# A change to a kernel

A Trainium2 kernel in raw Bass. Each change is traced through the code before it is run; then its result is given, and at the end why.

## The inputs

The reference program's inputs, by name, type and shape:

~~~text
L0_attn_x: float32 [2, 4096, 512]
L0_attn_Wk: float32 [512, 512]
L0_attn_Wr: float32 [512, 512]
L0_attn_Wo: float32 [512, 512]
L0_attn_time_decay: float32 [512]
L0_attn_time_first: float32 [512]
L0_ffn_gamma1: float32 [512]
L0_ffn_Wq: float32 [512, 512]
L0_ffn_bq: float32 [512]
L0_ffn_Wdown: float32 [512, 64]
L0_ffn_bdown: float32 [64]
L0_ffn_Wup: float32 [64, 1024]
L0_ffn_bup: float32 [1024]
L0_ffn_Wo: float32 [512, 512]
L0_ffn_bo: float32 [512]
L0_ffn_gamma2: float32 [512]
L0_ffn_Wg: float32 [512, 8]
L0_ffn_bg: float32 [8]
L0_ffn_We: float32 [8, 512, 512]
~~~

## The kernel

This version passes the check below. Parts that the changes do not touch are left out, as marked.

~~~python
from contextlib import ExitStack
import numpy as np
import concourse.bass as bass
from concourse import mybir
P = 128
B, L, C = 2, 4096, 512
T = 256
SUB = T // P
NT = B * L // T
CB = C // P
H, HD = 16, 32
LAT = 64
E = 8
G = 32
NJ = T // G
HF = CB // 2
F = H // CB
XS = 2048.0
NEG_INF = -1e38
ZMAX = 87.0
LN_EPS, RMS_EPS = 1e-5, 1e-6
SCAN_ROWS = 3 * HD + NJ
ALU = mybir.AluOpType
ACT = mybir.ActivationFunctionType
AX = mybir.AxisListType.X
F32, F16, I32 = mybir.dt.float32, mybir.dt.float16, mybir.dt.int32
RMAX = bass.bass_isa.ReduceOp.max
class Tile:
    def __init__(self, n, par, chunk):
        self.n, self.par, self.chunk = n, par, chunk
    def back(self, d):
        if isinstance(self.n, int) and self.n < d:
            return None
        return Tile(self.n - d, (self.par - d) % 2, None)
class Steps:
    def __init__(self, sem, unit=1, **counts):
        self.sem, self.unit, self.first, self.total = sem, unit, {}, 0
        for step, count in counts.items():
            self.first[step] = (self.total, count)
            self.total += count
    def done(self, tile, step, k=-1):
        first, count = self.first[step]
        assert k < count
        k = k % count
        return self.sem, tile.n * (self.total * self.unit) + (first + k + 1) * self.unit
BIG = ["k", "r", "o1", "q", "o2"] + [f"e{e}" for e in range(E)]
FIRST = ["k", "r", "o1", "q", "o2", "d", "g", "u"]
TURNED = ("k", "r", "o1")
IX = {name: n for n, name in enumerate(FIRST)}
BQ, BD, BU = 8, 9, 10
O_, C_, Q_, K_ = 8, 9, 10, 11
E0 = 12
IX |= {f"e{e}": E0 + e for e in range(E)}
NW = E0 + E
GAMMA_OF = {"q": 0, "d": 0, "g": 1} | {f"e{e}": 1 for e in range(E)}
SPLITS = [(name, b) for name in BIG[:5] for b in range(CB)] + [("d", b) for b in range(CB)] \
    + [("g", b) for b in range(CB)] + [("u", 0)] + [(name, b) for name in BIG[5:] for b in range(CB)]
def splits_in(i, k):
    if i == 0:
        small = {12: SPLITS[20:24], 13: SPLITS[24:28], 14: SPLITS[28:29]}
        return SPLITS[8 + k:9 + k] if k < 12 else small.get(k, [])
    return SPLITS[29 + 2 * k:31 + 2 * k]
def split_done(name, b=-1):
    return max(n for n, (x, c) in enumerate(SPLITS) if x == name and (b < 0 or c == b)) + 1
ATT_USES = ([("T", 0), ("T", 1), ("D", 0), ("Q", 0), ("Q", 1), ("K", 0), ("K", 1), ("V", 0), ("V", 1),
             ] + [("M", k) for k in range(8)] + [("S", 0)]
            + [x for k in range(7) for x in (("S", k + 1), ("PV", k))] + [("PV", 7)]
            + [("O", 0), ("O", 1), ("T2", 0), ("T2", 1), ("G", 0)])
ATT_RING = 4
ATT_BANK = {use: n % ATT_RING for n, use in enumerate(ATT_USES)}
def att_before(use):
    n = ATT_USES.index(use)
    for m in range(n - 1, -1, -1):
        if ATT_BANK[ATT_USES[m]] == ATT_BANK[use]:
            return ATT_USES[m], False
    for m in range(len(ATT_USES) - 1, -1, -1):
        if ATT_BANK[ATT_USES[m]] == ATT_BANK[use]:
            return ATT_USES[m], True
ORDER = [
    ("moe_acc", 0), ("att_stats", 0), ("moe_gate", 0), ("mix_turn", 0), ("att_norm", 0), ("moe", 0),
    ("moe", 1), ("att_rest", 0), ("att_turn", 0), ("mix_k", 0), ("att_latent", 0), ("att_q", 0),
    ("att_up", 0), ("mix_v", 0), ("mix_decay", 0), ("moe", 2), ("mix_exp", 0),
    ("mix_sum", 0), ("att_vt", 0), ("moe", 3), ("mix_rec", 0), ("mix_rec", 1), ("mix_scan", 0), ("moe", 4),
    ("att_max", 0), ("att_max", 1), ("moe", 5), ("att_max", 2), ("att_max", 3), ("att_m", 0), ("mix_num", 0),
    ("moe", 6), ("mix_gate", 0), ("moe", 7), ("mix_split", 0), ("mix_decay", 1), ("att_scores", 0),
    ("att_scores", 1), ("moe", 8), ("mix_exp", 1), ("att_probs", 0), ("att_scores", 2), ("att_probs", 1),
    ("mix_sum", 1), ("mix_rec", 2), ("pre_load", 0), ("att_scores", 3), ("moe", 9), ("att_probs", 2),
    ("att_scores", 4), ("att_probs", 3), ("att_scores", 5), ("moe", 10), ("att_probs", 4), ("mix_rec", 3),
    ("att_scores", 6), ("mix_scan", 1), ("att_probs", 5), ("att_scores", 7), ("moe", 11), ("att_probs", 6),
    ("att_probs", 7), ("att_back", 0), ("moe", 12), ("moe", 13), ("mix_num", 1), ("mix_gate", 1),
    ("att_project", 0), ("att_square", 0), ("att_norm2", 0), ("pre_stats", 0), ("mix_split", 1), ("moe", 14),
    ("moe", 15), ("att_turn2", 0), ("moe_store", 0), ("pre_norm", 0), ("mix_project", 0), ("att_gate", 0),
]
def build(nc, x, wk, wr, wo1, decay, first, gamma1, wq, bq, wdown, bdown, wup, bup, wo2, bo, gamma2,
          wg, bg, we, ident_in, kmask_in, qmask_in, out):
    with ExitStack() as ctx:
        def sb(name, shape, dt=F32):
            return ctx.enter_context(nc.sbuf_tensor(name, shape, dt))
        def sem(name):
            return ctx.enter_context(nc.semaphore(name))
        ctx.enter_context(nc.allow_non_contiguous_dma(reason="short columns of constants"))
        bank = [ctx.enter_context(nc.psum_tensor(f"bank{n}", [P, 512], F32)) for n in range(8)]
        moe_bank, mix_bank, att_bank = bank[0:2], bank[2:4], bank[4:8]
        w16 = {name: sb(f"w_{name}", [P, 2, CB, C], F16) for name in BIG}
        w16["d"] = sb("w_d", [P, 2, CB, 2 * LAT], F16)
        w16["g"] = sb("w_g", [P, 2, CB, E], F16)
        w16["u"] = sb("w_u", [P, 2, 2 * C], F16)
        ident = sb("ident", [P, P])
        wcol, ucol = sb("wcol", [P, CB]), sb("ucol", [P, CB])
        gam = sb("gam", [P, 2, CB])
        bqcol, bkcol, bvcol, bdcol = sb("bqcol", [P, CB]), sb("bkcol", [P, CB]), sb("bvcol", [P, CB]), sb("bdcol", [P, 1])
        bqs, bks, bds = sb("bqs", [P, CB]), sb("bks", [P, CB]), sb("bds", [P, 1])
        bo_row, bg_row = sb("bo_row", [P, C]), sb("bg_row", [P, SUB, E])
        mx = sb("mx", [P, NW, CB])
        bound, pw2, inv = sb("bound", [P, NW + 4]), sb("pw2", [P, NW]), sb("inv", [P, NW])
        scl = sb("scl", [P, NW, CB])
        col = sb("col", [P, 24])
        ee = sb("ee", [P, SUB, E])
        half4 = sb("half4", [P, 2, SUB])
        half = half4[:, 0, :]
        eps_ln, eps_rms, idle = sb("eps_ln", [P, SUB]), sb("eps_rms", [P, SUB]), sb("idle", [P, 1])
        ones4 = sb("ones4", [P, CB])
        names = ["k", "v", "o", "o_hi", "c", "q", "kk", "vv", "soft", "ot_hi", "x2", "g", "t0", "t1", "t2", "t3", "t4"]
        colof = {name: col[:, n:n + 1] for n, name in enumerate(names)}
        xk = sb("xk", [P, 1024])
        xk_rows = xk[:, :].rearrange("p (s c) -> p s c", s=SUB)
        k32 = xk[:, :].rearrange("p (b t) -> p b t", b=CB)
        v32 = sb("v32", [P, CB, T])
        xo16 = sb("xo16", [P, 2, CB, T], F16)
        wkv = sb("wkv", [P, 3, HF, T + 1])
        e1, e2, ev, zz = (sb(n, [P, HF, T]) for n in ("e1", "e2", "ev", "zz"))
        carry = [sb(f"carry{b}", [P, 3, CB]) for b in range(B)]
        st1, mv1 = sb("st1", [P, SUB, 6]), sb("mv1", [P, SUB, 2])
        ve1, rs1, nb1 = sb("ve1", [P, SUB]), sb("rs1", [P, SUB]), sb("nb1", [P, SUB])
        x1 = [sb(f"x1_{n}", [P, SUB, C]) for n in range(2)]
        x2 = sb("x2", [P, SUB, C])
        hrow = sb("hrow", [P, SUB * C])
        h_rows = hrow[:, :].rearrange("p (s c) -> p s c", s=SUB)
        on = hrow[:, :].rearrange("p (g d) -> p g d", d=HD)
        ht = sb("ht", [P, 1024])
        ht16 = ht[:, :].bitcast(F16).rearrange("p (l b t) -> p l b t", l=2, b=CB)
        ot32 = ht[:, :].rearrange("p (b t) -> p b t", b=CB)
        c32, c16 = sb("c32", [P, T]), sb("c16", [P, T], F16)
        t32 = sb("t32", [P, 2, T])
        qo16 = sb("qo16", [P, 2, CB, T], F16)
        k16 = sb("k16", [P, 2, CB, T], F16)
        va32 = ht[:, :].rearrange("p (g b j) -> p g b j", g=G, b=CB)
        vp = sb("vp", [P, G, HD + 1])
        qs, ks = sb("qs", [P, G, F, CB * NJ], F16), sb("ks", [P, G, F, CB * NJ], F16)
        pr = sb("pr", [P, 2, 4 * P])
        mcol, mturn, m16 = sb("mcol", [P, G]), sb("mturn", [P, CB * NJ]), sb("m16", [P, 2, CB * NJ], F16)
        rden = sb("rden", [P, G])
        st2, mv2 = sb("st2", [P, SUB, 6]), sb("mv2", [P, SUB, 2])
        var2, rs2, nb2 = sb("var2", [P, 2, SUB]), sb("rs2", [P, 2, SUB]), sb("nb2", [P, 2, SUB])
        ve3, rs3 = sb("ve3", [P, SUB]), sb("rs3", [P, SUB])
        msq = sb("msq", [P, SUB])
        gl, gmx, gsum = sb("gl", [P, SUB, E]), sb("gmx", [P, SUB]), sb("gsum", [P, SUB])
        gates = sb("gates", [P, SUB, E])
        h2t = sb("h2t", [P, 2, CB, T], F16)
        acc = sb("acc", [P, SUB, C])
        def grouped(split16, half_):
            return split16[:, half_, :, :].rearrange("p b t -> p (b t)").rearrange("p (g b j) -> p g b j", g=G, b=CB)
        def as_f32(flat):
            return flat.bitcast(F32).rearrange("p (b c) -> p b c", c=C)
        home = {"k": [as_f32(qs[:, :, :, :].rearrange("p g f x -> p (g f x)"))],
                "r": [as_f32(ks[:, :, :, :].rearrange("p g f x -> p (g f x)"))]}
        for name, after in zip(BIG[2:], BIG[3:]):
            home[name] = [as_f32(w16[after][:, :, :, :].rearrange("p l b c -> p (l b c)"))]
        home[BIG[-1]] = [as_f32(h2t[:, :, :, :].rearrange("p l b t -> p (l b t)")), acc[:, :, :]]
        d32 = hrow[:, 0:512].rearrange("p (b c) -> p b c", b=CB)
        g32 = hrow[:, 512:512 + CB * E].rearrange("p (b c) -> p b c", b=CB)
        u32 = x2[:, :, :].rearrange("p s c -> p (s c)")
        def f32_block(name, b):
            if name in ("d", "g"):
                return (d32 if name == "d" else g32)[:, b, :]
            if name == "u":
                return u32
            parts = home[name]
            size = CB // len(parts)
            return parts[b // size][:, b % size, :]
        def w16_block(name, half_, b):
            return w16["u"][:, half_, :] if name == "u" else w16[name][:, half_, b, :]
        def turned(n):
            return bank[n % 2][:, :]
        const_in, smalls_in = sem("const_in"), sem("smalls_in")
        weight_in = {name: sem(f"weight_in_{name}") for name in BIG}
        masks_in = sem("masks_in")
        set_dve, set_act, set_pool = sem("set_dve"), sem("set_act"), sem("set_pool")
        hi_done, lo_done, turn_done = sem("hi_done"), sem("lo_done"), sem("turn_done")
        x_in = Steps(sem("x_in"), 16, x=1)
        res_in = Steps(sem("res_in"), 16, x=1)
        stack_in = Steps(sem("stack_in"), 16, qk=24)
        m_in = Steps(sem("m_in"), 16, m=2 * F)
        stored = Steps(sem("stored"), 16, out=1)
        mix_pe = Steps(sem("mix_pe"), T=2, K=2, V=2, O=2)
        mix_act = Steps(sem("mix_act"), x_hi=2, k=2, v=2, r_0=1, e1_0=2, e2_0=1, th_0=1, o_hi_0=1,
                        r_1=1, e1_1=2, e2_1=1, th_1=1, o_hi_1=1)
        wkv_steps = ("carry", 1), ("pp", 2), ("z", 2), ("zc", 1), ("b", 2), ("rec", 2), ("ev", 1), ("a", 2), ("keep", 1), ("bv", 1), \
            ("num", 1), ("frac", 1), ("y", 1), ("gated", 1), ("o_lo", 1)
        wkv_pool = ("d1", 1), ("d2", 1), ("den", 1)
        pre_dve = Steps(sem("pre_dve"), stats=2, idle=1, aggr=2, shift=1)
        pre_act = Steps(sem("pre_act"), norm=2)
        pre_pool = Steps(sem("pre_pool"), eps=1, rstd=1)
        mix_dve = Steps(sem("mix_dve"), x_lo=2,
                        **{f"{s}_{h}": c for h in (0, 1) for s, c in wkv_steps}, x1=2)
        mix_pool = Steps(sem("mix_pool"), **{f"{s}_{h}": c for h in (0, 1) for s, c in wkv_pool})
        att_pe = Steps(sem("att_pe"), **{f"{n}{k}": 1 for n, k in ATT_USES})
        att_act = Steps(sem("att_act"), h=2, xn=2, h_hi=2, c=2, q=8, k=8, v=4, ex=8, ot_hi=2, sq=2,
                        h2=2, h2_hi=2)
        att_dve = Steps(sem("att_dve"), stats=2, idle=1, aggr=2, var=2, shift=2, h_lo=2, c_lo=1,
                        vt=1, smax=8, m_turn=1, m_hi=1, m_lo=1, norm=16, ot=1, ot_lo=2, x2=2, h2_lo=2)
        gate_dve = Steps(sem("gate_dve"), gl=1, gmax=1, gsub=1, gsum=1, grec=1, gmul=1, gates=1)
        gate_act = Steps(sem("gate_act"), ge=1)
        att_pool = Steps(sem("att_pool"), rstd=1, xb=2, q_lo=4, k_lo=4, rms=2)
        acc_pool = Steps(sem("acc_pool"), acc=2)
        moe_pe = Steps(sem("moe_pe"), u=2 * E)
        moe_dve = Steps(sem("moe_dve"), u=2 * E)
        def mix_reader(use, k):
            return {"T": (mix_dve, "x_lo", k), "K": (mix_act, "k", k), "V": (mix_act, "v", k),
                    "O": (mix_dve, "x1", k)}[use]
        def att_reader(use, k):
            return {"T": (att_dve, "h_lo", k), "D": (att_act, "c", 0), "Q": (att_act, "q", 4 * k + 2),
                    "K": (att_act, "k", 4 * k + 2), "V": (att_act, "v", 2 * k + 1),
                    "M": (att_dve, "smax", k), "S": (att_act, "ex", k), "PV": (att_dve, "norm", 2 * k + 1),
                    "O": (att_dve, "x2", k), "T2": (att_dve, "h2_lo", k),
                    "G": (gate_dve, "gl", 0)}[use]
        def pipeline(eng, steps, split=None, between=None):
            def iteration(i, par, chunk):
                flat = isinstance(i, int)
                tiles = {}
                if not flat or i + 1 < NT:
                    tiles["pre"] = Tile(i + 1, 1 - par, chunk + par)
                if not flat or i < NT:
                    tiles["mix"] = Tile(i, par, chunk)
                if not flat or 1 <= i <= NT:
                    tiles["att"] = Tile(i - 1, 1 - par, None)
                if not flat or 2 <= i:
                    tiles["moe"] = Tile(i - 2, par, chunk - 1)
                for name, k in ORDER:
                    stage_name = name.split("_")[0]
                    if split and name == "moe" and flat and i < 2:
                        split(i, k)
                    if name in steps and stage_name in tiles:
                        steps[name](tiles[stage_name], k)
            for name, k in ORDER:
                if name in steps and name.startswith("pre"):
                    steps[name](Tile(0, 0, 0), k)
            if between:
                between()
            for i in range(4):
                iteration(i, i % 2, i // 2)
            with eng.Fori(0, (NT - 6) // 2) as pair:
                for par in range(2):
                    iteration(pair * 2 + (4 + par), par, pair + 2)
            for i in range(NT - 2, NT + 2):
                iteration(i, i % 2, i // 2)
        weight_dram = {"k": wk, "r": wr, "o1": wo1, "q": wq, "o2": wo2}
        weight_dram |= {f"e{e}": we[e] for e in range(E)}
        block = ctx.enter_context(nc.Block())
        def rows(dram, tile):
            view = dram[tile.par].rearrange("(n s p) c -> n p s c", s=SUB, p=P)
            if isinstance(tile.chunk, int):
                return view[tile.chunk]
            return view[bass.ds(tile.chunk, 1)].rearrange("n p s c -> (n p) s c")
        @block.sync
        def _(sp):
            def load_weight(name):
                view = weight_dram[name].rearrange("(b p) c -> p b c", p=P)
                b = 0
                for part in home[name]:
                    sp.dma_start(part, view[:, b:b + part.shape[1], :]).then_inc(weight_in[name], 16)
                    b += part.shape[1]
            for name in FIRST[:5]:
                load_weight(name)
            sp.dma_start(ident[:, :], ident_in).then_inc(const_in, 16)
            for tile_, dram in ((wcol, decay), (ucol, first), (gam[:, 0, :], gamma1), (gam[:, 1, :], gamma2), (bqcol, bq)):
                sp.dma_start(tile_[:, :], dram.rearrange("(b p) -> p b", p=P)).then_inc(const_in, 16)
            bup_v = bup.rearrange("(b f k d) -> k f d b", f=4, k=2, d=HD)
            for f in range(4):
                sp.dma_start(bkcol[f * HD:(f + 1) * HD, :], bup_v[0, f]).then_inc(const_in, 16)
                sp.dma_start(bvcol[f * HD:(f + 1) * HD, :], bup_v[1, f]).then_inc(const_in, 16)
            for n in range(2):
                sp.dma_start(bdcol[n * LAT:(n + 1) * LAT, :], bdown.rearrange("(p a) -> p a", a=1)).then_inc(const_in, 16)
            sp.dma_start(bo_row[:, :], bo.partition_broadcast(P)).then_inc(const_in, 16)
            for s in range(SUB):
                sp.dma_start(bg_row[:, s, :], bg.partition_broadcast(P)).then_inc(const_in, 16)
            for n in range(2):
                sp.dma_start(d32[:, :, n * LAT:(n + 1) * LAT], wdown.rearrange("(b p) c -> p b c", p=P)).then_inc(smalls_in, 16)
                for k in range(2):
                    sp.dma_start(u32[n * LAT:(n + 1) * LAT, k * C:(k + 1) * C].rearrange("p (g d) -> p g d", g=H),
                                 wup.rearrange("l (g k d) -> k l g d", g=H, k=2)[k]).then_inc(smalls_in, 16)
            sp.dma_start(g32, wg.rearrange("(b p) c -> p b c", p=P)).then_inc(smalls_in, 16)
            def rest():
                for e in range(E):
                    load_weight(f"e{e}")
                sp.wait_ge(lo_done, split_done("r"))
                sp.dma_start(ks[3 * HD:SCAN_ROWS + 2, :, :, :], kmask_in.rearrange("a (g f x) -> a g f x", f=F, g=G)).then_inc(masks_in, 16)
                sp.dma_start(qs[3 * HD:SCAN_ROWS, :, :, :], qmask_in.rearrange("a (g f x) -> a g f x", f=F, g=G)).then_inc(masks_in, 16)
            def pre_load(t, _):
                if t.back(1):
                    sp.wait_ge(*mix_dve.done(t.back(1), "z_1"))
                    sp.wait_ge(*mix_pool.done(t.back(1), "d2_1"))
                sp.dma_start(xk_rows, rows(x, t)).then_inc(x_in.sem, 16)
            def mix_k(t, _):
                if t.back(2):
                    sp.wait_ge(*acc_pool.done(t.back(2), "acc"))
                sp.dma_start(x1[t.par][:, :, :], rows(x, t)).then_inc(res_in.sem, 16)
            def att_up(t, _):
                for src, dst, name, first in ((qo16, qs, "q", (0, 1)), (k16, ks, "k", (0, 2))):
                    rest = 3 - sum(first)
                    for f in range(4):
                        for n in first:
                            if f == 0 and n == 0:
                                sp.wait_ge(*att_act.done(t, name))
                            sp.dma_start(dst[n * HD:(n + 1) * HD, :, f, :],
                                         grouped(src, 0)[f * HD:(f + 1) * HD].rearrange("p g b j -> p g (b j)")).then_inc(stack_in.sem, 16)
                    sp.wait_ge(*att_pool.done(t, f"{name}_lo"))
                    for f in range(4):
                        sp.dma_start(dst[rest * HD:(rest + 1) * HD, :, f, :],
                                     grouped(src, 1)[f * HD:(f + 1) * HD].rearrange("p g b j -> p g (b j)")).then_inc(stack_in.sem, 16)
            def att_m(t, _):
                for l, step in enumerate(("m_hi", "m_lo")):
                    sp.wait_ge(*att_dve.done(t, step))
                    for f in range(F):
                        sp.dma_start(qs[SCAN_ROWS + l:SCAN_ROWS + l + 1, :, f, :], m16[f * G:(f + 1) * G, l, :]).then_inc(m_in.sem, 16)
            def moe_store(t, _):
                sp.wait_ge(*moe_dve.done(t, "u"))
                sp.dma_start(rows(out, t), acc[:, :, :]).then_inc(stored.sem, 16)
            pipeline(sp, {"pre_load": pre_load, "mix_k": mix_k, "att_up": att_up, "att_m": att_m,
                          "moe_store": moe_store}, between=rest)
            sp.wait_ge(*stored.done(Tile(NT - 1, 1, 0), "out"))
        @block.gpsimd
        def _(pool):
            pool.memset(half4[:, :, :], -0.5).then_inc(set_pool, 1)
            pool.memset(eps_ln[:, :], LN_EPS).then_inc(set_pool, 1)
            pool.memset(eps_rms[:, :], RMS_EPS).then_inc(set_pool, 1)
            pool.wait_ge(set_dve, MAXES)
            pool.partition_all_reduce(bound[:, 0:E0], bound[:, 0:E0], P, RMAX).then_inc(set_pool, 1)
            def split(i, k):
                if (i, k) == (0, 15):
                    pool.wait_ge(set_dve, EXPERT_MAXES)
                    pool.partition_all_reduce(bound[:, E0:NW], bound[:, E0:NW], P, RMAX).then_inc(set_pool, 1)
            def pre_stats(t, _):
                pool.wait_ge(*pre_dve.done(t, "aggr"))
                nc.gpsimd.tensor_tensor(ve1[:, :], mv1[:, :, 1], eps_ln[:, :], ALU.add).then_inc(pre_pool.sem, 1)
                pool.wait_ge(*pre_pool.done(t, "eps"))
                nc.gpsimd.tensor_tensor(rs1[:, :], ve1[:, :], half, ALU.pow).then_inc(pre_pool.sem, 1)
            def mix_decay(t, h):
                pool.wait_ge(*mix_dve.done(t, f"pp_{h}"))
                nc.gpsimd.tensor_tensor(e1[:, :, :], wkv[:, 0, :, 0:T], wkv[:, 0, :, 1:T + 1], ALU.subtract).then_inc(mix_pool.sem, 1)
                nc.gpsimd.tensor_tensor(e2[:, :, :], k32[:, HF * h:HF * h + HF, :], wkv[:, 0, :, 1:T + 1], ALU.subtract)\
                    .then_inc(mix_pool.sem, 1)
            def mix_sum(t, h):
                pool.wait_ge(*mix_dve.done(t, f"b_{h}"))
                pool.wait_ge(*mix_act.done(t, f"r_{h}"))
                nc.gpsimd.tensor_tensor(zz[:, :, :], wkv[:, 2, :, 0:T], zz[:, :, :], ALU.add).then_inc(mix_pool.sem, 1)
            def att_stats(t, _):
                pool.wait_ge(*att_dve.done(t, "var"))
                nc.gpsimd.tensor_tensor(rs2[:, :, :], var2[:, :, :], half4[:, :, :], ALU.pow).then_inc(att_pool.sem, 1)
            def att_rest(t, _):
                for s in range(SUB):
                    pool.wait_ge(*att_act.done(t, "xn", s))
                    nc.gpsimd.tensor_tensor(x2[:, s, :], x2[:, s, :], bo_row[:, :], ALU.add).then_inc(att_pool.sem, 1)
            def lo_half(t, step, dst):
                for b in range(CB):
                    pool.wait_ge(*att_act.done(t, step, 2 * b + 1))
                    nc.gpsimd.tensor_tensor(grouped(dst, 1)[:, :, b, :], t32[:, b % 2, :].rearrange("p (g j) -> p g j", g=G),
                                            grouped(dst, 0)[:, :, b, :], ALU.subtract).then_inc(att_pool.sem, 1)
            def att_q(t, _):
                lo_half(t, "q", qo16)
            def att_up(t, _):
                lo_half(t, "k", k16)
            def att_square(t, _):
                pool.wait_ge(*att_act.done(t, "sq"))
                nc.gpsimd.tensor_tensor(ve3[:, :], msq[:, :], eps_rms[:, :], ALU.add).then_inc(att_pool.sem, 1)
                pool.wait_ge(*att_pool.done(t, "rms", 0))
                nc.gpsimd.tensor_tensor(rs3[:, :], ve3[:, :], half, ALU.pow).then_inc(att_pool.sem, 1)
            def moe_acc(t, _):
                if t.back(1):
                    pool.wait_ge(*stored.done(t.back(1), "out"))
                else:
                    pool.wait_ge(lo_done, len(SPLITS))
                for s in range(SUB):
                    nc.gpsimd.tensor_tensor(acc[:, s, :], x1[t.par][:, s, :], x2[:, s, :], ALU.add).then_inc(acc_pool.sem, 1)
            pipeline(pool, {"pre_stats": pre_stats, "mix_decay": mix_decay, "mix_sum": mix_sum, "att_stats": att_stats,
                            "att_rest": att_rest, "att_q": att_q, "att_up": att_up, "att_square": att_square,
                            "moe_acc": moe_acc}, split)
        @block.scalar
        def _(act):
            act.wait_ge(const_in, 16 * CONSTS)
            nc.scalar.activation(wcol[:, :], wcol[:, :], ACT.Exp).then_inc(set_act, 1)
            def split_block(n):
                name, b = SPLITS[n]
                if name in BIG:
                    act.wait_ge(weight_in[name], 16 * len(home[name]))
                    before = BIG.index(name) - 1
                    if before >= 2 and b == 0:
                        act.wait_ge(lo_done, split_done(BIG[before]))
                if name in TURNED:
                    act.wait_ge(turn_done, n + 1)
                nc.scalar.activation(w16_block(name, 0, b), turned(n) if name in TURNED else f32_block(name, b), ACT.Copy,
                                     scale=scl[:, IX[name], b:b + 1]).then_inc(hi_done, 1)
            def split(i, k):
                for name, b in splits_in(i, k):
                    if (name, b) == ("e0", 0):
                        act.wait_ge(set_dve, SET_DVE)
                    split_block(SPLITS.index((name, b)))
            act.wait_ge(set_dve, SCALES)
            for n in range(2 * CB):
                split_block(n)
            def pre_norm(t, _):
                act.wait_ge(*pre_dve.done(t, "shift"))
                for s in range(SUB):
                    nc.scalar.activation(xk_rows[:, s, :], xk_rows[:, s, :], ACT.Identity, bias=nb1[:, s:s + 1], scale=rs1[:, s:s + 1])\
                        .then_inc(pre_act.sem, 1)
            def mix_turn(t, _):
                for b in range(2):
                    act.wait_ge(*mix_pe.done(t, "T", b))
                    if b == 0 and t.back(1):
                        act.wait_ge(*mix_pe.done(t.back(1), "O"))
                    nc.scalar.activation(xo16[:, 0, 2 * b:2 * b + 2, :], mix_bank[b][:, :], ACT.Copy, scale=XS)\
                        .then_inc(mix_act.sem, 1)
            def mix_k(t, _):
                for b in range(2):
                    act.wait_ge(*mix_pe.done(t, "K", b))
                    nc.scalar.activation(k32[:, 2 * b:2 * b + 2, :], mix_bank[b][:, :], ACT.Copy, scale=colof["k"])\
                        .then_inc(mix_act.sem, 1)
            def mix_v(t, _):
                for b in range(2):
                    act.wait_ge(*mix_pe.done(t, "V", b))
                    nc.scalar.activation(v32[:, 2 * b:2 * b + 2, :], mix_bank[b][:, :], ACT.Copy, scale=colof["v"])\
                        .then_inc(mix_act.sem, 1)
# ... lines 433 to 441 left out
            def mix_num(t, h):
                act.wait_ge(*mix_dve.done(t, f"a_{h}"))
                nc.scalar.activation(e1[:, :, :], v32[:, HF * h:HF * h + HF, :], ACT.Tanh, scale=0.5).then_inc(mix_act.sem, 1)
            def mix_split(t, h):
                act.wait_ge(*mix_dve.done(t, f"gated_{h}"))
                nc.scalar.activation(xo16[:, 0, HF * h:HF * h + HF, :], e2[:, :, :], ACT.Copy, scale=colof["o_hi"])\
                    .then_inc(mix_act.sem, 1)
            def att_norm(t, _):
                act.wait_ge(*att_dve.done(t, "shift"))
                if t.back(1):
                    act.wait_ge(*att_pe.done(t.back(1), "T21"))
                for s in range(SUB):
                    nc.scalar.activation(h_rows[:, s, :], x1[t.par][:, s, :], ACT.Identity, bias=nb2[:, 1, s:s + 1], scale=rs2[:, 1, s:s + 1])\
                        .then_inc(att_act.sem, 1)
            def att_rest(t, _):
                if t.back(1):
                    act.wait_ge(*acc_pool.done(t.back(1), "acc"))
                for s in range(SUB):
                    nc.scalar.activation(x2[:, s, :], x1[t.par][:, s, :], ACT.Identity, bias=nb2[:, 0, s:s + 1], scale=rs2[:, 0, s:s + 1])\
                        .then_inc(att_act.sem, 1)
            def att_turn(t, _):
                for b in range(2):
                    act.wait_ge(*att_pe.done(t, f"T{b}"))
                    nc.scalar.activation(ht16[:, 0, 2 * b:2 * b + 2, :], att_bank[ATT_BANK["T", b]][:, :], ACT.Copy, scale=XS)\
                        .then_inc(att_act.sem, 1)
            def att_latent(t, _):
                act.wait_ge(*att_pe.done(t, "D0"))
                nc.scalar.activation(c32[:, :], att_bank[ATT_BANK["D", 0]][:, 0:T], ACT.Identity, bias=bds[:, 0:1], scale=colof["c"])\
                    .then_inc(att_act.sem, 1)
                act.wait_ge(*att_act.done(t, "c", 0))
                nc.scalar.activation(c16[:, :], c32[:, :], ACT.Copy).then_inc(att_act.sem, 1)
            def att_q(t, _):
                heads(t, "Q", "q", qo16, colof["q"], bqs, "q_lo", None)
            def heads(t, use, step, dst, scale, bias, lo, before):
                for b in range(CB):
                    act.wait_ge(*att_pe.done(t, f"{use}{b // 2}"))
                    if b >= 2:
                        act.wait_ge(*att_pool.done(t, lo, b - 2))
                    elif before:
                        act.wait_ge(*att_pool.done(t, before, b + 2))
                    nc.scalar.activation(t32[:, b % 2, :], att_bank[ATT_BANK[use, b // 2]][:, (b % 2) * T:(b % 2) * T + T],
                                         ACT.Identity, bias=bias[:, b:b + 1], scale=scale).then_inc(att_act.sem, 1)
# ... lines 484 to 486 left out
            def att_up(t, _):
                heads(t, "K", "k", k16, colof["kk"], bks, "k_lo", "q_lo")
                if t.back(1):
                    act.wait_ge(*att_dve.done(t.back(1), "ot_lo"))
# ... lines 491 to 495 left out
            def att_scores(t, k):
                act.wait_ge(*att_pe.done(t, f"S{k}"))
                if k >= 2:
                    act.wait_ge(*att_pe.done(t, f"PV{k - 2}"))
                nc.scalar.activation(pr[:, k % 2, :], att_bank[ATT_BANK["S", k]][:, :], ACT.Exp, scale=colof["soft"])\
                    .then_inc(att_act.sem, 1)
            def att_back(t, _):
                act.wait_ge(*att_dve.done(t, "ot"))
                for h in range(2):
                    nc.scalar.activation(qo16[:, 0, HF * h:HF * h + HF, :], ot32[:, HF * h:HF * h + HF, :], ACT.Copy, scale=colof["ot_hi"])\
                        .then_inc(att_act.sem, 1)
            def att_square(t, _):
                for s in range(SUB):
                    act.wait_ge(*att_dve.done(t, "x2", s))
                    nc.scalar.activation(h_rows[:, s, :], x2[:, s, :], ACT.Square, scale=float(C) ** -0.5,
                                         accum_out=msq[:, s:s + 1]).then_inc(att_act.sem, 1)
            def att_norm2(t, _):
                act.wait_ge(*att_pool.done(t, "rms"))
                for s in range(SUB):
                    nc.scalar.activation(h_rows[:, s, :], x2[:, s, :], ACT.Copy, scale=rs3[:, s:s + 1]).then_inc(att_act.sem, 1)
# ... lines 516 to 524 left out
            def moe_gate(t, _):
                act.wait_ge(*gate_dve.done(t, "gsub"))
                nc.scalar.activation(gl[:, :, :], gl[:, :, :], ACT.Exp).then_inc(gate_act.sem, 1)
            pipeline(act, {"pre_norm": pre_norm, "att_norm": att_norm, "att_rest": att_rest, "att_norm2": att_norm2, "mix_turn": mix_turn, "mix_k": mix_k, "mix_v": mix_v, "mix_exp": mix_exp,
                           "mix_num": mix_num, "mix_split": mix_split, "att_turn": att_turn,
                           "att_latent": att_latent, "att_q": att_q, "att_up": att_up,
                           "att_scores": att_scores, "att_back": att_back, "att_square": att_square,
                           "att_turn2": att_turn2, "moe_gate": moe_gate}, split)
        @block.vector
        def _(dve):
            count = [0]
            def link(ins):
                count[0] += 1
                ins.then_inc(set_dve, 1)
                dve.wait_ge(set_dve, count[0])
            def mark(ins):
                count[0] += 1
                ins.then_inc(set_dve, 1)
            V = nc.vector
# ... lines 544 to 551 left out
            def largest(name):
                dve.wait_ge(weight_in[name], 16 * len(home[name]))
                b = 0
                for part in home[name]:
                    mark(V.tensor_reduce(mx[:, IX[name], b:b + part.shape[1]], part, AX, ALU.max, apply_absolute_value=True))
                    b += part.shape[1]
            def largest_with_gamma(names):
                for name in names:
                    if name in GAMMA_OF:
                        mark(V.tensor_tensor(mx[:, IX[name], :], mx[:, IX[name], :], gam[:, GAMMA_OF[name], :], ALU.mult))
# ... lines 562 to 578 left out
            def bcol(n):
                return bound[:, n:n + 1]
# ... lines 581 to 588 left out
            def powers(lo_, hi_):
                link(V.tensor_scalar(pw2[:, lo_:hi_].bitcast(I32), pw2[:, lo_:hi_].bitcast(I32), 0x7F800000, None, ALU.bitwise_and))
                link(V.reciprocal(inv[:, lo_:hi_], pw2[:, lo_:hi_]))
            powers(0, E0)
            def p(n):
                n = IX[n] if isinstance(n, str) else n
                return pw2[:, n:n + 1]
            def i_(n):
                return inv[:, n:n + 1]
            def scale_weights(names):
                for name in names:
                    mark(V.tensor_scalar(scl[:, IX[name], :], ones4[:, :], i_(IX[name]), 2.0 ** 14, ALU.mult, ALU.mult))
                dve.wait_ge(set_dve, count[0])
                for name in names:
                    if name in GAMMA_OF:
                        mark(V.tensor_tensor(scl[:, IX[name], :], scl[:, IX[name], :], gam[:, GAMMA_OF[name], :], ALU.mult))
            scale_weights(FIRST)
            def product(dst, a, b, factor):
                mark(V.tensor_scalar(dst, a, b, factor, ALU.mult, ALU.mult))
            def times(dst, a, factor):
                mark(V.tensor_scalar(dst, a, factor, None, ALU.mult))
# ... lines 610 to 617 left out
            product(colof["soft"], p(Q_), p(K_), 2.0 ** -22 * float(HD) ** -0.5)
            times(colof["ot_hi"], i_(K_), 2.0 ** 14)
            product(colof["x2"], p(K_), p("o2"), 2.0 ** -28)
            times(colof["g"], p("g"), 2.0 ** -25)
# ... lines 622 to 632 left out
            def split_block(n):
                name, b = SPLITS[n]
                dve.wait_ge(hi_done, n + 1)
                V.scalar_tensor_tensor(out=w16_block(name, 1, b), in0=turned(n) if name in TURNED else f32_block(name, b),
                                       scalar=scl[:, IX[name], b:b + 1], in1=w16_block(name, 0, b),
                                       op0=ALU.mult, op1=ALU.subtract).then_inc(lo_done, 1)
# ... lines 639 to 660 left out
            def lo(out_, in_, scale, hi):
                return V.scalar_tensor_tensor(out=out_, in0=in_, scalar=scale, in1=hi, op0=ALU.mult, op1=ALU.subtract)
            def pre_stats(t, _):
                dve.wait_ge(*x_in.done(t, "x"))
                for s in range(SUB):
                    V.bn_stats(st1[:, s, :], xk_rows[:, s, :]).then_inc(pre_dve.sem, 1)
                dve.wait_ge(*pre_dve.done(t, "stats"))
                V.memset(idle[:, :], 0.0).then_inc(pre_dve.sem, 1)
                for s in range(SUB):
                    V.bn_aggr(mv1[:, s, :], st1[:, s, :]).then_inc(pre_dve.sem, 1)
            def pre_norm(t, _):
                dve.wait_ge(*pre_pool.done(t, "rstd"))
                V.scalar_tensor_tensor(out=nb1[:, :], in0=mv1[:, :, 0], scalar=-1.0, in1=rs1[:, :], op0=ALU.mult, op1=ALU.mult)\
                    .then_inc(pre_dve.sem, 1)
            def mix_turn(t, _):
                for b in range(2):
                    dve.wait_ge(*mix_act.done(t, "x_hi", b))
                    lo(xo16[:, 1, 2 * b:2 * b + 2, :], mix_bank[b][:, :], XS, xo16[:, 0, 2 * b:2 * b + 2, :]).then_inc(mix_dve.sem, 1)
# ... lines 679 to 691 left out
            def scan(h, n, src):
                for c in range(HF):
                    V.tensor_tensor_scan(wkv[:, n, c, 1:T + 1], e1[:, c, :], src[:, c, :], wkv[:, n, c, 0:1],
                                         ALU.mult, ALU.add).then_inc(mix_dve.sem, 1)
            def mix_sum(t, h):
                dve.wait_ge(*mix_act.done(t, f"e2_{h}"))
                scan(h, 2, e2)
            def mix_scan(t, h):
                dve.wait_ge(*mix_act.done(t, "v", h))
                V.tensor_tensor(ev[:, :, :], e2[:, :, :], v32[:, HF * h:HF * h + HF, :], ALU.mult).then_inc(mix_dve.sem, 1)
                dve.wait_ge(*mix_dve.done(t, f"ev_{h}"))
                scan(h, 1, ev)
            def mix_num(t, h):
                vh = v32[:, HF * h:HF * h + HF, :]
                prev_a, prev_b = wkv[:, 1, :, 0:T], wkv[:, 2, :, 0:T]
                dve.wait_ge(*mix_dve.done(t, f"a_{h}"))
                V.tensor_copy(carry[t.par][:, :, HF * h:HF * h + HF], wkv[:, :, :, T]).then_inc(mix_dve.sem, 1)
                V.tensor_tensor(e2[:, :, :], prev_b, vh, ALU.mult).then_inc(mix_dve.sem, 1)
                dve.wait_ge(*mix_dve.done(t, f"bv_{h}"))
                V.tensor_tensor(e2[:, :, :], prev_a, e2[:, :, :], ALU.subtract).then_inc(mix_dve.sem, 1)
            def mix_rec(t, n):
                h, c = n // HF, n % HF
                dve.wait_ge(*mix_pool.done(t, f"den_{h}"))
                V.reciprocal(zz[:, c, :], zz[:, c, :]).then_inc(mix_dve.sem, 1)
# ... lines 716 to 725 left out
            def mix_split(t, h):
                dve.wait_ge(*mix_act.done(t, f"o_hi_{h}"))
                lo(xo16[:, 1, HF * h:HF * h + HF, :], e2[:, :, :], colof["o_hi"], xo16[:, 0, HF * h:HF * h + HF, :])\
                    .then_inc(mix_dve.sem, 1)
            def mix_project(t, _):
                dve.wait_ge(*res_in.done(t, "x"))
                for s in range(SUB):
                    dve.wait_ge(*mix_pe.done(t, "O", s))
                    V.scalar_tensor_tensor(out=x1[t.par][:, s, :], in0=mix_bank[s][:, :], scalar=colof["o"],
                                           in1=x1[t.par][:, s, :], op0=ALU.mult, op1=ALU.add).then_inc(mix_dve.sem, 1)
# ... lines 736 to 747 left out
            def att_norm(t, _):
                dve.wait_ge(*att_pool.done(t, "rstd"))
                for n in range(2):
                    V.scalar_tensor_tensor(out=nb2[:, n, :], in0=mv2[:, :, 0], scalar=-1.0, in1=rs2[:, n, :], op0=ALU.mult, op1=ALU.mult)\
                        .then_inc(att_dve.sem, 1)
            def att_turn(t, _):
                for b in range(2):
                    dve.wait_ge(*att_act.done(t, "h_hi", b))
                    lo(ht16[:, 1, 2 * b:2 * b + 2, :], att_bank[ATT_BANK["T", b]][:, :], XS, ht16[:, 0, 2 * b:2 * b + 2, :])\
                        .then_inc(att_dve.sem, 1)
            def att_latent(t, _):
                dve.wait_ge(*att_act.done(t, "c"))
                V.tensor_tensor(c16[LAT:2 * LAT, :], c32[LAT:2 * LAT, :], c16[LAT:2 * LAT, :], ALU.subtract).then_inc(att_dve.sem, 1)
            def att_vt(t, _):
                dve.wait_ge(*att_act.done(t, "v"))
                V.transpose(vp[:, :, 0:HD], va32[:, :, :, :].rearrange("p g b j -> p g (b j)")).then_inc(att_dve.sem, 1)
            def att_max(t, n):
                for k in range(2 * n, 2 * n + 2):
                    dve.wait_ge(*att_pe.done(t, f"M{k}"))
                    V.tensor_reduce(mcol[:, 4 * k:4 * k + 4], att_bank[ATT_BANK["M", k]][:, :].rearrange("p (g x) -> p g x", g=4),
                                    AX, ALU.max).then_inc(att_dve.sem, 1)
            def att_m(t, _):
                dve.wait_ge(*att_dve.done(t, "smax"))
                V.transpose(mturn[:, :], mcol[:, :]).then_inc(att_dve.sem, 1)
                dve.wait_ge(*att_dve.done(t, "m_turn"))
                V.tensor_scalar(m16[:, 0, :], mturn[:, :], -2.0 ** -14, None, ALU.mult).then_inc(att_dve.sem, 1)
                dve.wait_ge(*att_dve.done(t, "m_hi"))
                lo(m16[:, 1, :], mturn[:, :], -2.0 ** -14, m16[:, 0, :]).then_inc(att_dve.sem, 1)
            def att_probs(t, k):
                pv = att_bank[ATT_BANK["PV", k]][:, 0:4 * (HD + 1)].rearrange("p (g d) -> p g d", g=4)
                dve.wait_ge(*att_pe.done(t, f"PV{k}"))
                V.reciprocal(rden[:, 4 * k:4 * k + 4], pv[:, :, HD]).then_inc(att_dve.sem, 1)
                dve.wait_ge(*att_dve.done(t, "norm", 2 * k))
                V.tensor_tensor(on[:, 4 * k:4 * k + 4, :], pv[:, :, 0:HD],
                                rden[:, 4 * k:4 * k + 4].unsqueeze(2).to_broadcast([P, 4, HD]), ALU.mult).then_inc(att_dve.sem, 1)
            def att_back(t, _):
                dve.wait_ge(*att_dve.done(t, "norm"))
                V.transpose(ot32.rearrange("p b (g j) -> p g b j", g=G), on[:, :, :].rearrange("p g (b j) -> p g b j", b=CB)).then_inc(att_dve.sem, 1)
                for h in range(2):
                    dve.wait_ge(*att_act.done(t, "ot_hi", h))
                    lo(qo16[:, 1, HF * h:HF * h + HF, :], ot32[:, HF * h:HF * h + HF, :], colof["ot_hi"],
                       qo16[:, 0, HF * h:HF * h + HF, :]).then_inc(att_dve.sem, 1)
            def att_project(t, _):
                for s in range(SUB):
                    dve.wait_ge(*att_pe.done(t, f"O{s}"))
                    dve.wait_ge(*att_pool.done(t, "xb", s))
                    V.scalar_tensor_tensor(out=x2[:, s, :], in0=att_bank[ATT_BANK["O", s]][:, :], scalar=colof["x2"],
                                           in1=x2[:, s, :], op0=ALU.mult, op1=ALU.add).then_inc(att_dve.sem, 1)
            def att_turn2(t, _):
                for b in range(2):
                    dve.wait_ge(*att_act.done(t, "h2_hi", b))
                    lo(h2t[:, 1, 2 * b:2 * b + 2, :], att_bank[ATT_BANK["T2", b]][:, :], XS, h2t[:, 0, 2 * b:2 * b + 2, :])\
                        .then_inc(att_dve.sem, 1)
            def moe_gate(t, _):
                def bcast(a):
                    return a[:, :].unsqueeze(2).to_broadcast([P, SUB, E])
# ... lines 804 to 818 left out
                V.tensor_tensor(gates[:, :, :], gl[:, :, :], ee[:, :, :], ALU.mult).then_inc(gate_dve.sem, 1)
            def moe(t, u):
                e, s = u // SUB, u % SUB
                if u == 0:
# ... lines 823 to 827 left out
                V.scalar_tensor_tensor(out=acc[:, s, :], in0=moe_bank[u % 2][:, :], scalar=gates[:, s, e:e + 1],
                                       in1=acc[:, s, :], op0=ALU.mult, op1=ALU.add).then_inc(moe_dve.sem, 1)
            pipeline(dve, {"pre_stats": pre_stats, "pre_norm": pre_norm, "mix_turn": mix_turn, "mix_decay": mix_decay, "mix_sum": mix_sum, "mix_scan": mix_scan,
                           "mix_num": mix_num, "mix_rec": mix_rec, "mix_gate": mix_gate, "mix_split": mix_split,
                           "mix_project": mix_project, "att_stats": att_stats, "att_norm": att_norm,
                           "att_turn": att_turn, "att_latent": att_latent, "att_vt": att_vt, "att_max": att_max,
                           "att_m": att_m, "att_probs": att_probs, "att_back": att_back,
                           "att_project": att_project, "att_turn2": att_turn2,
                           "moe_gate": moe_gate, "moe": moe}, split)
        @block.tensor
        def _(pe):
            PASSES = ((0, 0), (1, 0), (0, 1))
            def product(dst, blocks):
                last = len(blocks) * len(PASSES) - 1
                n = 0
                for left, right in blocks:
                    for a, b in PASSES:
                        ins = nc.tensor.matmul(dst, left(a), right(b), start=(n == 0), stop=(n == last))
                        n += 1
                return ins
# ... lines 848 to 856 left out
            def split(i, k):
                for name, b in splits_in(i, k):
                    if name in TURNED:
                        split_block(SPLITS.index((name, b)))
# ... lines 861 to 863 left out
            def turn(rows_, banks, steps, sem_, waits):
                for b in range(2):
                    waits(b)
                    for c in range(2):
                        for s in range(SUB):
                            ins = nc.tensor.transpose(banks[b][:, c * T + s * P:c * T + (s + 1) * P],
                                                      rows_[:, s, (2 * b + c) * P:(2 * b + c + 1) * P], ident[:, :])
                    ins.then_inc(sem_, 1)
            def mix_free(t, use, k):
                before = {"T": ("O", True), "K": ("T", False), "V": ("K", False), "O": ("V", False)}[use]
                steps, step, n = mix_reader(before[0], k)
                if not before[1]:
                    pe.wait_ge(*steps.done(t, step, n))
                elif t.back(1):
                    pe.wait_ge(*steps.done(t.back(1), step, n))
            def att_free(t, use, k):
                (before, n), earlier = att_before((use, k))
                steps, step, m = att_reader(before, n)
                if not earlier:
                    pe.wait_ge(*steps.done(t, step, m))
                elif t.back(1):
                    pe.wait_ge(*steps.done(t.back(1), step, m))
            def channel(dst, name, blk, src, width=P):
                return product(dst, [(lambda a, kb=kb: w16[name][:, a, kb, blk * width:(blk + 1) * width],
                                      lambda b, kb=kb: src[:, b, kb, :]) for kb in range(CB)])
            def token(dst, name, s, src):
                return product(dst, [(lambda a, kb=kb: src[:, a, kb, s * P:(s + 1) * P],
                                      lambda b, kb=kb: w16[name][:, b, kb, :]) for kb in range(CB)])
            def mix_turn(t, _):
                pe.wait_ge(*pre_act.done(t, "norm"))
                turn(xk_rows, mix_bank, mix_pe, mix_pe.sem, lambda b: mix_free(t, "T", b))
            def mix_in(t, use, name):
                for b in range(2):
                    mix_free(t, use, b)
                    for c in range(2):
                        ins = channel(mix_bank[b][:, c * T:(c + 1) * T], name, 2 * b + c, xo16)
                    ins.then_inc(mix_pe.sem, 1)
            def mix_k(t, _):
                pe.wait_ge(*mix_dve.done(t, "x_lo"))
                if not t.back(1):
                    pe.wait_ge(lo_done, split_done("r"))
                mix_in(t, "K", "k")
            def mix_v(t, _):
                mix_in(t, "V", "r")
            def mix_project(t, _):
                pe.wait_ge(*mix_dve.done(t, "o_lo_1"))
                if not t.back(1):
                    pe.wait_ge(lo_done, split_done("o1"))
                for s in range(SUB):
                    mix_free(t, "O", s)
                    token(mix_bank[s][:, :], "o1", s, xo16).then_inc(mix_pe.sem, 1)
            def att_turn(t, _):
                pe.wait_ge(*att_act.done(t, "h"))
                turn(h_rows, [att_bank[ATT_BANK["T", b]] for b in range(2)], att_pe, att_pe.sem, lambda b: att_free(t, "T", b))
            def att_latent(t, _):
                pe.wait_ge(*att_dve.done(t, "h_lo"))
                if not t.back(1):
                    pe.wait_ge(lo_done, split_done("u"))
                att_free(t, "D", 0)
                channel(att_bank[ATT_BANK["D", 0]][:, 0:T], "d", 0, ht16).then_inc(att_pe.sem, 1)
            def att_q(t, _):
                for b in range(2):
                    att_free(t, "Q", b)
                    for c in range(2):
                        ins = channel(att_bank[ATT_BANK["Q", b]][:, c * T:(c + 1) * T], "q", 2 * b + c, ht16)
                    ins.then_inc(att_pe.sem, 1)
# ... lines 930 to 940 left out
            def group(stacked, n_rows, g):
                return stacked[0:n_rows, g, :, :].rearrange("p f x -> p (f x)")
# ... lines 943 to 961 left out
            def att_probs(t, k):
                if k == 0:
                    pe.wait_ge(*att_dve.done(t, "vt"))
                att_free(t, "PV", k)
                pe.wait_ge(*att_act.done(t, "ex", k))
                for n in range(4):
                    ins = nc.tensor.matmul(att_bank[ATT_BANK["PV", k]][:, n * (HD + 1):(n + 1) * (HD + 1)],
                                           pr[:, k % 2, n * P:(n + 1) * P], vp[:, 4 * k + n, :], start=True, stop=True)
                ins.then_inc(att_pe.sem, 1)
            def att_project(t, _):
                pe.wait_ge(*att_dve.done(t, "ot_lo"))
                for s in range(SUB):
                    att_free(t, "O", s)
                    token(att_bank[ATT_BANK["O", s]][:, :], "o2", s, qo16).then_inc(att_pe.sem, 1)
            def att_turn2(t, _):
                pe.wait_ge(*att_act.done(t, "h2"))
                turn(h_rows, [att_bank[ATT_BANK["T2", b]] for b in range(2)], att_pe, att_pe.sem, lambda b: att_free(t, "T2", b))
            def att_gate(t, _):
                pe.wait_ge(*att_dve.done(t, "h2_lo"))
                att_free(t, "G", 0)
                for s in range(SUB):
                    ins = token(att_bank[ATT_BANK["G", 0]][:, s * E:(s + 1) * E], "g", s, h2t)
                ins.then_inc(att_pe.sem, 1)
            def moe(t, u):
                if u >= 2:
                    pe.wait_ge(*moe_dve.done(t, "u", u - 2))
                elif t.back(1):
                    pe.wait_ge(*moe_dve.done(t.back(1), "u", 2 * E - 2 + u))
                elif u == 0:
                    pe.wait_ge(lo_done, len(SPLITS))
                token(moe_bank[u % 2][:, :], f"e{u // SUB}", u % SUB, h2t).then_inc(moe_pe.sem, 1)
            pipeline(pe, {"mix_turn": mix_turn, "mix_k": mix_k, "mix_v": mix_v, "mix_project": mix_project,
                          "att_turn": att_turn, "att_latent": att_latent, "att_q": att_q, "att_up": att_up, "att_max": att_max, "att_scores": att_scores, "att_probs": att_probs,
                          "att_project": att_project, "att_turn2": att_turn2,
                          "att_gate": att_gate, "moe": moe}, split)
CONSTS = 1 + 5 + 8 + 2 + 1 + SUB
MAX_DONE = 7
MAXES = MAX_DONE + 5 + 7 + 3 + 1
SCALES = MAXES + 10 + 8 + 3 + 12 + 3 + 4 + 1
EXPERT_MAXES = SCALES + E + 1 + E + 1
SET_DVE = EXPERT_MAXES + 3 + 2 * E + SUB
def masks():
    j = np.arange(H * T) % NJ
    same = (j[None, :] == np.arange(NJ)[:, None]).astype(np.float16)
    km = same * np.float16(2.0 ** 15)
    qm = (1 - same) * np.float16(-65504.0)
    km = np.concatenate([km, np.full((2, H * T), 2.0 ** 14, np.float16)])
    return np.ascontiguousarray(km), np.ascontiguousarray(qm)
_INS = ["attn_x", "attn_Wk", "attn_Wr", "attn_Wo", "attn_time_decay", "attn_time_first", "ffn_gamma1",
        "ffn_Wq", "ffn_bq", "ffn_Wdown", "ffn_bdown", "ffn_Wup", "ffn_bup", "ffn_Wo", "ffn_bo",
        "ffn_gamma2", "ffn_Wg", "ffn_bg", "ffn_We"]
def kernel(**inputs):
# ... lines 1014 to 1019 left out
    args = [nc.dram_tensor(n, a.shape, mybir.dt.from_np(a.dtype), kind="ExternalInput").ap() for n, a in arrays.items()]
    out = nc.dram_tensor("result", (B, L, C), F32, kind="ExternalOutput").ap()
# ... lines 1022 to 1025 left out
~~~

## The check

Each version is built for the chip and then run in the instruction-level simulator with its race detector on. The run must end, and the outputs must be finite and agree with the reference within bounds. A version can fail by a data race, a semaphore race, a deadlock, NaN or inf, wrong values, a read of memory that it has not written, or a refusal by the build. The simulator fills memory that was never written with NaN and refuses most reads of bytes that still belong to an earlier tile.

## Change 1, to the kernel above

~~~diff
--- before.py
+++ after.py
@@ -78,9 +78,9 @@
             return ATT_USES[m], True
 ORDER = [
     ("moe_acc", 0), ("att_stats", 0), ("moe_gate", 0), ("mix_turn", 0), ("att_norm", 0), ("moe", 0),
-    ("moe", 1), ("att_rest", 0), ("att_turn", 0), ("mix_k", 0), ("att_latent", 0), ("att_q", 0),
+    ("moe", 1), ("att_turn", 0), ("mix_k", 0), ("att_latent", 0), ("att_q", 0),
     ("att_up", 0), ("mix_v", 0), ("mix_decay", 0), ("moe", 2), ("mix_exp", 0),
-    ("mix_sum", 0), ("att_vt", 0), ("moe", 3), ("mix_rec", 0), ("mix_rec", 1), ("mix_scan", 0), ("moe", 4),
+    ("mix_sum", 0), ("att_vt", 0), ("att_rest", 0), ("moe", 3), ("mix_rec", 0), ("mix_rec", 1), ("mix_scan", 0), ("moe", 4),
     ("att_max", 0), ("att_max", 1), ("moe", 5), ("att_max", 2), ("att_max", 3), ("att_m", 0), ("mix_num", 0),
     ("moe", 6), ("mix_gate", 0), ("moe", 7), ("mix_split", 0), ("mix_decay", 1), ("att_scores", 0),
     ("att_scores", 1), ("moe", 8), ("mix_exp", 1), ("att_probs", 0), ("att_scores", 2), ("att_probs", 1),
@@ -205,7 +205,7 @@
                         **{f"{s}_{h}": c for h in (0, 1) for s, c in wkv_steps}, x1=2)
         mix_pool = Steps(sem("mix_pool"), **{f"{s}_{h}": c for h in (0, 1) for s, c in wkv_pool})
         att_pe = Steps(sem("att_pe"), **{f"{n}{k}": 1 for n, k in ATT_USES})
-        att_act = Steps(sem("att_act"), h=2, xn=2, h_hi=2, c=2, q=8, k=8, v=4, ex=8, ot_hi=2, sq=2,
+        att_act = Steps(sem("att_act"), h=2, h_hi=2, c=2, q=8, k=8, v=4, xn=2, ex=8, ot_hi=2, sq=2,
                         h2=2, h2_hi=2)
         att_dve = Steps(sem("att_dve"), stats=2, idle=1, aggr=2, var=2, shift=2, h_lo=2, c_lo=1,
                         vt=1, smax=8, m_turn=1, m_hi=1, m_lo=1, norm=16, ot=1, ot_lo=2, x2=2, h2_lo=2)
~~~

### Trace

1. The hunks, in order.
 - `ORDER`, first line: `("att_rest", 0)` leaves its place before `("att_turn", 0)`. It touches the ScalarE `att_rest` (writes `x2`, increments `att_act`) and the GpSimd `att_rest` (rewrites `x2`, increments `att_pool`).
 - `ORDER`, second line: `("att_rest", 0)` returns after `("att_vt", 0)`, behind `att_q` and `att_up`.
 - `att_act = Steps(...)`: `xn=2` moves from behind `h` to behind `v`. `att_pool = Steps(...)` is not in the diff.

2. `att_act` numbering against the new ScalarE order. ScalarE now runs `att_norm` (h), `att_turn` (h_hi), `att_latent` (c), `att_q` (q), `att_up` (k, v), `att_rest` (xn), `att_scores` (ex). For tile 0 the table gives h 1-2, h_hi 3-4, c 5-6, q 7-14, k 15-22, v 23-26, xn 27-28, ex 29-36. Order and table agree as far as the printed lines and declared counts go. The waits on h, h_hi and c each name the increment that is meant.

3. Does `att_pool` agree with the new GpSimd order? The table is `Steps(sem("att_pool"), rstd=1, xb=2, q_lo=4, k_lo=4, rms=2)`, total 13. For tile 0 it assigns rstd 1, xb 2-3, q_lo 4-7, k_lo 8-11, rms 12-13. The GpSimd stages in the new `ORDER` are `att_stats`, `att_q`, `att_up`, `att_rest`, `att_square`. The real counts are rstd 1, q_lo 2-5, k_lo 6-9, xb 10-11, rms 12-13. The q_lo waits therefore ask for two more than the matching increments supply, and the xb waits for eight fewer. What that does depends on which wait comes first.

4. First attention tile, iteration i = 1, `tiles["att"] = Tile(0, 0, None)`. GpSimd `att_stats` brings `att_pool` to 1. DVE `att_norm` waits for `att_pool.done(t, "rstd")` = 1 and passes. ScalarE `att_norm` writes `h_rows`, the transposes run, then come h_hi, h_lo and the latent product. Nothing here waits on xn or xb: the `hrow` and `ht` accesses are ordered by h, T, h_hi and h_lo as before.

5. `att_q` on ScalarE, `heads(t, "Q", "q", qo16, colof["q"], bqs, "q_lo", None)`.
 - b = 0 and b = 1: `before` is None, so only `att_pe` Q0 is waited for. Each writes `t32[:, b, :]`. The tail of the loop body is partly left out, but `q=8` over four blocks and the reader's index `2 * b + 1` give two increments per block. `att_act` reaches 10.
 - b = 2: `act.wait_ge(*att_pool.done(t, lo, b - 2))` is `done(t, "q_lo", 0)` = 0 * 13 + 3 + 0 + 1 = 4. ScalarE holds until `att_pool` >= 4.

6. `att_q` on GpSimd, `lo_half(t, "q", qo16)`.
 - b = 0 waits for `att_act.done(t, "q", 1)` = 8, passes, and `att_pool` becomes 2.
 - b = 1 waits for q index 3 = 10, passes, and `att_pool` becomes 3.
 - b = 2 waits for q index 5 = 12. That increment belongs to ScalarE's b = 2 block, which is behind the wait of step 5.
 So ScalarE needs `att_pool` 4 and has 3, while GpSimd needs `att_act` 12 and has 10.

7. Can anything else supply the fourth `att_pool` increment? Every printed increment of `att_pool.sem` is in the gpsimd block: `att_stats`, `att_rest`, `lo_half`, `att_square`. The two xb increments that used to fill 2 and 3 are now behind `att_q` and `att_up` in the same program, and the wait of step 6 stands in front of them. With the old order rstd plus xb made 3, and q_lo 0 made 4, exactly what ScalarE asks for. The cycle holds on every schedule, since both programs are in order.

8. Remaining places. `att_pool.done(t, "xb", s)` in DVE `att_project` is 2 or 3, which q_lo 0 and 1 would now satisfy, so it would no longer order `x2` against GpSimd's bias add. Sync's `done(t, "q_lo")` = 7 would pass only after k_lo 1. DVE `att_project` and its premature xb wait lie beyond the stuck point, because tile 0 cannot finish q. The moved `x2` write still waits for the previous tile's `acc_pool`, and for tile 0 it is never reached.

9. Could a race or bad read come before the stall? Up to `att_q` of tile 0 the only altered items are the `att_act` numbers of step 2, which match their increments, and the absence of `x2` writes, which nothing reads before `att_project`. The mix stages of tile 1 keep their own semaphores.

10. Weighing: the certain fault met first is the cycle ScalarE (`att_pool` >= 4) and GpSimd (`att_act` >= 12) at block b = 2 of the first tile's `att_q`. The loose xb wait is a possible race, but it is unreachable. The forecast is a deadlock in iteration 1.

Verdict before the run: it deadlocks (chance of passing: 2 in 100).

### Result

The version deadlocked.

~~~text
DeadlockException: Deadlock detected!
simulate(): machine quiescent with 62 timeline(s) still parked — deadlock:
  core 0 I-102: parked on SemWait { wait: SyncWait { sync_type: semaphore, id: 135, ant_name: Some("att_act"), wait_mode: sem_ge_imm, wait_value: Some(14), wait_reg: None }, receive_overhead_ns: 0 }
  core 0 I-1215: parked on SemWait { wait: SyncWait { sync_type: semaphore, id: 139, ant_name: Some("att_pool"), wait_mode: sem_ge_imm, wait_value: Some(4), wait_reg: None }, receive_overhead_ns: 8 }
  core 0 I-2992: parked on SemWait { wait: SyncWait { sync_type: semaphore, id: 119, ant_name: Some("hi_done"), wait_mode: sem_ge_imm, wait_value: Some(34), wait_reg: None }, receive_overhead_ns: 7 }
[cut]
~~~

## Trying a fix

Steps 3 to 7 found it: I-1215's `att_pool` 4 is ScalarE's wait in step 5; GpSimd's `att_act` 12 is not shown, as the message is cut. I-102's 14 is Sync's whole-`q` wait. `att_pool` must follow GpSimd's new order, `xb` after `k_lo`.

~~~diff
--- before.py
+++ after.py
@@ -212,5 +212,5 @@
         gate_dve = Steps(sem("gate_dve"), gl=1, gmax=1, gsub=1, gsum=1, grec=1, gmul=1, gates=1)
         gate_act = Steps(sem("gate_act"), ge=1)
-        att_pool = Steps(sem("att_pool"), rstd=1, xb=2, q_lo=4, k_lo=4, rms=2)
+        att_pool = Steps(sem("att_pool"), rstd=1, q_lo=4, k_lo=4, xb=2, rms=2)
         acc_pool = Steps(sem("acc_pool"), acc=2)
         moe_pe = Steps(sem("moe_pe"), u=2 * E)
~~~

The total stays 13. For tile 0 `q_lo` becomes 2-5, `k_lo` 6-9 and `xb` 10-11, as GpSimd issues them, so ScalarE's block 2 asks for 2 and `att_project` again waits for the bias add. The later `x2` write keeps its `acc_pool` wait, and `x1` is not reloaded before that sum. The remaining risk is a left-out line that leaned on the early `att_rest`; it looks small. Chance of passing: 93 in 100.

The patched version passed the check.

The run confirms that the one line cures the fault: ScalarE and GpSimd both get past `att_q`, and the check passes (not run on a chip). No wait is added, and the later `att_rest` and the new `att_act` table are kept. The same line also mends the `xb` waits in `att_project`. The forecast's remaining risk was a guess at left-out lines, and the run showed no such fault.

## Why change 1 failed

The rule comes from the code: `Steps.done` turns a step name into a count by its place in the table, so the table must list increments in the order the engine makes them. Before the change GpSimd ran `att_rest` ahead of `att_q`, as `att_pool` listed `xb` ahead of `q_lo`. A chip would be harmed too: the debugging-hangs page of the Trainium skill names unsatisfiable semaphore waits as a cause of hangs.

The trace in hindsight. The forecast was right and by the real cause. Steps 5 and 6 decided it, and both recount correctly. Step 9 is false in "which nothing reads before `att_project`": GpSimd's `att_rest` reads `x2` in its bias add, and the "u" split reads it earlier as `u32`. The conclusion survives, since the moved stage is not reached. Step 5's two increments per block rested partly on left-out lines; the declared `q=8` and the waits at 4 and 14 in the message agree with it. Step 8's loose `xb` wait, 2 or 3, came from the same unchanged table, and the stall kept it out of reach. Whether it would have left a race is not settled: Sync's whole-`k_lo` wait, 11 in that version, comes after both bias adds, and the PE waits that could carry this order to `att_project` are left out. The patched version has `xb` at 10 and 11, so the wait is right again.

To carry over. When a stage moves in an order shared by several engines, list each engine that runs it and recount every counter table whose increments it makes, not only the table the change edits.
